# A change to a kernel

A Trainium2 kernel in Tile. Each change is traced through the code before it is run; then its result is given, and at the end why.

## The inputs

From the reference program:

~~~python
kernel_name = 'mk_prb_d1_jaxref_r4_309c20'
def setup_inputs(seed: int=0):
    np.random.seed(seed)
    _w = jnp.asarray
    def _L0_attn_setup():
        import jax, jax.numpy as jnp
        import numpy as np
        B, T, C = (8, 256, 512)
        def wkv(time_decay, time_first, k, v):
            w = -jnp.exp(time_decay)
            u = time_first
            b, t, c = k.shape
            k_t = jnp.transpose(k, (1, 0, 2))
            v_t = jnp.transpose(v, (1, 0, 2))
            def step(carry, kv):
                p, q, o = carry
                kt, vt = kv
                no = jnp.maximum(o, u + kt)
                A = jnp.exp(o - no)
                Bc = jnp.exp(u + kt - no)
                y = (A * p + Bc * vt) / (A * q + Bc)
                no2 = jnp.maximum(w + o, kt)
                A2 = jnp.exp(w + o - no2)
                B2 = jnp.exp(kt - no2)
                return ((A2 * p + B2 * vt, A2 * q + B2, no2), y)
            init = (jnp.zeros((b, c), k.dtype), jnp.zeros((b, c), k.dtype), jnp.full((b, c), -1e+38, k.dtype))
            _, y = jax.lax.scan(step, init, (k_t, v_t))
            return jnp.transpose(y, (1, 0, 2))
        key = jax.random.key(seed)
        k1, k2, k3, k4, k5 = jax.random.split(key, 5)
        x = jax.random.normal(k1, (B, T, C), dtype=jnp.float32)
        W_rvk = jax.random.normal(k2, (3 * C, C), dtype=jnp.float32) / np.sqrt(C).astype(np.float32)
        W_out = jax.random.normal(k3, (C, C), dtype=jnp.float32) / np.sqrt(C).astype(np.float32)
        time_decay = jax.random.normal(k4, (C,), dtype=jnp.float32) * 0.1
        time_first = jax.random.normal(k5, (C,), dtype=jnp.float32) * 0.1
        return {'x': x, 'W_rvk': W_rvk, 'W_out': W_out, 'time_decay': time_decay, 'time_first': time_first}
    _L0_attn_in = _L0_attn_setup()
    def _L0_ffn_setup():
        import jax, jax.numpy as jnp
        import numpy as np
        B, S, H = (2, 512, 512)
        INTER = 256
        N_ROUTED = 8
        ZERO = 4
        TOTAL = N_ROUTED + ZERO
        TOP_K = 2
        SCALE = 1.5
        key = jax.random.key(seed)
        k0, k1, k2, k3, k4, k5 = jax.random.split(key, 6)
        w = 0.02
        return {'hidden_states': jax.random.normal(k0, (B, S, H), jnp.float32), 'classifier_w': jax.random.normal(k1, (TOTAL, H), jnp.float32) * w, 'e_score_correction_bias': jax.random.normal(k2, (TOTAL,), jnp.float32) * w, 'gate_w': jax.random.normal(k3, (N_ROUTED, INTER, H), jnp.float32) * w, 'up_w': jax.random.normal(k4, (N_ROUTED, INTER, H), jnp.float32) * w, 'down_w': jax.random.normal(k5, (N_ROUTED, H, INTER), jnp.float32) * w}
    _L0_ffn_in = _L0_ffn_setup()
    _d = {'L0_attn_x': _L0_attn_in['x'], 'L0_attn_W_rvk': _L0_attn_in['W_rvk'], 'L0_attn_W_out': _L0_attn_in['W_out'], 'L0_attn_time_decay': _L0_attn_in['time_decay'], 'L0_attn_time_first': _L0_attn_in['time_first'], 'L0_ffn_classifier_w': _L0_ffn_in['classifier_w'], 'L0_ffn_e_score_correction_bias': _L0_ffn_in['e_score_correction_bias'], 'L0_ffn_gate_w': _L0_ffn_in['gate_w'], 'L0_ffn_up_w': _L0_ffn_in['up_w'], 'L0_ffn_down_w': _L0_ffn_in['down_w']}
    _x0 = _d['L0_attn_x']
    _d['L0_attn_x'] = jax.random.normal(jax.random.fold_in(jax.random.key(seed), 1), (1, 2048, 512), dtype=_x0.dtype)
    del _x0
    return _d
~~~

## The kernel

This version passes the check below. Lines that stand in the diff are not repeated here, as marked.

~~~python
from contextlib import ExitStack
import numpy as np
import concourse.bass as bass
import concourse.tile as tile
from concourse import mybir
from concourse._compat import with_exitstack
from concourse.masks import make_identity, make_upper_triangular
F32 = mybir.dt.float32
BF16 = mybir.dt.bfloat16
I32 = mybir.dt.int32
U16 = mybir.dt.uint16
AF = mybir.ActivationFunctionType
ALU = mybir.AluOpType
AX = mybir.AxisListType
SP = mybir.EngineType.SP
P = 128
T = 2048
C = 512
CC = C // P
TB = 512
NTB = T // TB
NJ = TB // P
NT = T // P
E = 8
ET = 12
INTER = 256
IC = INTER // P
SCALE = 1.5
EPS = 1e-5
LOW = -3.0e38
O_INIT = -1.0e38
TILES = 25
MAX_TILES = 40
FAR = 8192.0
NV = 5
QW = 32
@with_exitstack
def layer(ctx: ExitStack, tc: tile.TileContext, x, w_rvk, w_out, decay, first, cls, ebias, gu, down, out):
    nc = tc.nc
    def pool(name, bufs, **kw):
# ... lines 41 to 56 stand in the diff
    ps_mm = pool("ps_mm", 2, space=bass.MemoryType.PSUM)
    ps_gu = pool("ps_gu", 2, space=bass.MemoryType.PSUM)
    ps_o = pool("ps_o", 2, space=bass.MemoryType.PSUM)
    ps_tr = pool("ps_tr", 2, space=bass.MemoryType.PSUM)
# ... lines 61 to 70 stand in the diff
            xt[i] = t[:, j, :]
    wrvk_sb = {}
    def load_w(n):
        wrvk_sb[n] = keep.tile([P, CC, C], F32, tag=f"wrvk{n}", name=f"wrvk{n}")
        nc.sync.dma_start(wrvk_sb[n], w_rvk[n])
    load_x(0)
    load_w(2)
    cls_sb = const.tile([P, CC, QW], F32, tag="cls", name="cls_sb")
    nc.sync.dma_start(cls_sb, cls)
    load_x(1)
    load_x(2)
    load_x(3)
    load_w(1)
    load_w(0)
    bias_sb = const.tile([P, ET], F32, tag="bias", name="bias_sb")
    nc.sync.dma_start(bias_sb, ebias.partition_broadcast(P))
    wdec = const.tile([P, CC], F32, tag="wdec", name="wdec")
    nc.sync.dma_start(wdec, decay)
    first_sb = const.tile([P, CC], F32, tag="first", name="first_sb")
    nc.sync.dma_start(first_sb, first)
    wout_sb = keep.tile([P, CC, C], F32, tag="wout", name="wout_sb")
    nc.sync.dma_start(wout_sb, w_out)
    def store_xn(b):
        for j in range(NJ):
            i = b * NJ + j
            nc.sync.dma_start(xs[i * P : (i + 1) * P, :], xt[i])
    blank = basep.tile([P, C], F32, tag="base", name="blank")
    nc.gpsimd.memset(blank, 0.0)
    def begin_output():
        nc.gpsimd.tensor_copy(spare[:, 1:2], mx[:, 0:1])
        for b in range(NTB):
            bs = slice(b * TB, (b + 1) * TB)
            nc.gpsimd.dma_start(out[bs, :], x[bs, :])
        nc.gpsimd.dma_start(out[T:, :], blank)
    ident = const.tile([P, P], F32, tag="ident", name="ident")
    make_identity(nc, ident)
    eps_sb = const.tile([P, 2], F32, tag="eps", name="eps_sb")
    nc.gpsimd.memset(eps_sb[:, 0:1], EPS)
    quarters = const.tile([P, ET], F32, tag="quarters", name="quarters")
    nc.gpsimd.tensor_add(quarters, ident[:, 0:ET], ident[:, QW : QW + ET])
    for q in range(2, CC):
        nc.gpsimd.tensor_add(quarters, quarters, ident[:, q * QW : q * QW + ET])
    before = const.tile([P, P], BF16, tag="before", name="before")
    make_upper_triangular(nc, before, 1.0, diag=False)
    ones = const.tile([P, P], BF16, tag="ones", name="ones")
    nc.gpsimd.memset(ones, 1.0)
# ... lines 117 to 124 stand in the diff
        return t
    lane = iota([P], [[1, P]], 0, "lane", BF16)
    tiles128 = iota([MAX_TILES], [[P, MAX_TILES]], 0, "tiles128", BF16)
    tiles_f = iota([MAX_TILES], [[1, MAX_TILES]], 0, "tiles_f", F32)
    steps = iota([NT], [[P, NT]], 0, "steps", F32)
# ... lines 130 to 135 stand in the diff
    nc.gpsimd.memset(hotb[:, NT, :], 0.0)
    state = []
    for c in range(CC):
        s = const.tile([P, 5], F32, tag=f"state{c}", name=f"state{c}")
        nc.gpsimd.memset(s, 0.0)
        nc.gpsimd.memset(s[:, 0:1], O_INIT)
        state.append(s)
    nc.scalar.activation(eps_sb[:, 1:2], eps_sb[:, 0:1], AF.Sqrt)
    mv = const.tile([P, NT, 2], F32, tag="mv", name="mv")
    rstd = const.tile([P, NT], F32, tag="rstd", name="rstd")
    shift = const.tile([P, NT], F32, tag="shift", name="shift")
    xnT = {}
    pl = ps_o.tile([P, NT, ET], F32, tag="o", name="pl")
    def norm(b):
        js = slice(b * NJ, (b + 1) * NJ)
        for j in range(NJ):
            i = b * NJ + j
            st = small.tile([P, 6], F32, tag="st", name=f"st{i}")
            nc.vector.bn_stats(st, xt[i])
            nc.vector.bn_aggr(mv[:, i, :], st)
        var = mv[:, js, 1]
        ve = small.tile([P, NJ], F32, tag="ve", name=f"ve{b}")
        nc.vector.tensor_scalar_add(ve, var, EPS)
        sd = small.tile([P, NJ], F32, tag="sd", name=f"sd{b}")
        nc.scalar.activation(sd, var, AF.Sqrt, bias=eps_sb[:, 0:1])
        r0 = small.tile([P, NJ], F32, tag="r0", name=f"r0{b}")
        nc.vector.reciprocal(r0, sd)
        sq = small.tile([P, NJ], F32, tag="sq", name=f"sq{b}")
        nc.vector.tensor_mul(sq, r0, r0)
        nc.vector.tensor_mul(sq, sq, ve)
        nc.vector.tensor_scalar(sq, sq, -0.5, 1.5, ALU.mult, ALU.add)
        nc.vector.tensor_mul(rstd[:, js], r0, sq)
        nc.vector.scalar_tensor_tensor(shift[:, js], mv[:, js, 0], -1.0, rstd[:, js], ALU.mult, ALU.mult)
        for j in range(NJ):
            i = b * NJ + j
            t, r = xt[i], rstd[:, i : i + 1]
            if j % 2 == 0:
                nc.vector.tensor_scalar(t, t, mv[:, i, 0:1], r, ALU.subtract, ALU.mult)
            else:
# ... lines 175 to 181 stand in the diff
            else:
                pt = ps_gu.tile([P, TB], F32, tag="gu", name=f"pt{b}_{c}")
            for j in range(NJ):
                nc.tensor.transpose(pt[:, j * P : (j + 1) * P], xt[b * NJ + j][:, c * P : (c + 1) * P], ident)
            nc.scalar.copy(xnT[b][:, c, :], pt)
    lgs = {}
    def logits(b):
        lg = ps_tr.tile([P, TB], F32, tag="tr", name=f"lg{b}")
        for c in range(CC):
            nc.tensor.matmul(
                lg[c * QW : (c + 1) * QW, :],
                cls_sb[:, c, :],
                xnT[b][:, c, :],
                start=True,
                stop=True,
                tile_position=(0, c * QW),
            )
        lgs[b] = rows.tile([P, TB], F32, tag="rb", name=f"lgs{b}")
        nc.scalar.copy(lgs[b], lg)
    def add_quarters(b):
        for j in range(NJ):
            nc.tensor.matmul(
# ... lines 204 to 238 stand in the diff
        nc.vector.tensor_tensor_scan(o2, w.to_broadcast([P, TB]), k, s[:, 0:1], ALU.add, ALU.max)
        a2 = wk.tile([P, TB], F32, tag="a2", name=f"a2{n}")
        nc.vector.scalar_tensor_tensor(a2, o, w, o2, ALU.add, ALU.subtract)
        nc.vector.tensor_sub(b2, k, o2)
        yield
# ... lines 244 to 249 stand in the diff
        nc.vector.tensor_tensor_scan(sq, bs, a2, s[:, 3:4], ALU.add, ALU.mult)
        nc.vector.tensor_mul(bv, b2, v)
        nc.vector.tensor_tensor_scan(sp, bvs, a2, s[:, 4:5], ALU.add, ALU.mult)
        er = kvr[b, c, "r"]
        den = wk1.tile([P, TB], F32, tag="den", name=f"den{n}")
        nc.vector.scalar_tensor_tensor(den, b2, cf, sq, ALU.mult, ALU.add)
        nc.vector.scalar_tensor_tensor(den, er, 1.0, den, ALU.add, ALU.mult)
        num = wk.tile([P, TB], F32, tag="a2", name=f"num{n}")
        nc.vector.scalar_tensor_tensor(num, bv, cf, sp, ALU.mult, ALU.add)
        yield
        if b + 1 < NTB:
# ... lines 261 to 280 stand in the diff
    turn_block(0)
    for b in range(NTB):
        if b + 1 < NTB:
            norm(b + 1)
        fill(1 if b else 2)
        logits(b)
# ... lines 287 to 296 stand in the diff
        return a.unsqueeze(2).to_broadcast([P, NT, ET])
    def per_tile(a, n=ET):
        return a.unsqueeze(1).to_broadcast([P, NT, n])
    mx = narrow("mx")
    nc.vector.tensor_reduce(mx, pl, AX.X, ALU.max)
    probs = wide("probs")
    nc.vector.tensor_tensor(probs, pl, per_expert(mx), ALU.subtract)
    nc.scalar.activation(probs, probs, AF.Exp)
    nc.scalar.activation(wdec, wdec, AF.Exp)
    begin_output()
    sm = narrow("sm")
    nc.vector.tensor_reduce(sm, probs, AX.X, ALU.add)
    nc.vector.reciprocal(sm, sm)
    nc.vector.tensor_tensor(probs, probs, per_expert(sm), ALU.mult)
    biased = wide("biased")
    nc.vector.tensor_tensor(biased, probs, per_tile(bias_sb), ALU.add)
    hot = wide("hot", 2)
    def best(n):
        top = narrow("top")
        nc.vector.tensor_reduce(top, biased, AX.X, ALU.max)
        h = hot[:, n]
        nc.vector.tensor_tensor(h, biased, per_expert(top), ALU.is_equal)
        nc.vector.tensor_tensor(h, h, per_tile(rank), ALU.mult)
        at = narrow("at")
        nc.vector.tensor_reduce(at, h, AX.X, ALU.max)
        nc.vector.tensor_tensor(h, h, per_expert(at), ALU.is_equal)
    best(0)
    nc.vector.scalar_tensor_tensor(biased, hot[:, 0], LOW, biased, ALU.mult, ALU.add)
    best(1)
    nc.vector.tensor_add(hotb[:, :NT, :], hot[:, 0, :, :E], hot[:, 1, :, :E])
    fill(9)
    pc = ps_o.tile([P, NT + 1, E], F32, tag="o", name="pc")
    nc.tensor.matmul(
        pc, ones, hotb[:, NT, :].unsqueeze(1).to_broadcast([P, NT + 1, E]), start=True, stop=False
    )
    for j in range(NT):
        nc.tensor.matmul(
            pc[:, j + 1 :, :],
            ones,
            hotb[:, j, :].unsqueeze(1).to_broadcast([P, NT - j, E]),
            start=False,
# ... lines 338 to 344 stand in the diff
    far = rp.tile([P, 2, NT], F32, tag="far", name="far")
    nc.vector.tensor_scalar(far, real, -FAR, FAR, ALU.mult, ALU.add)
    nc.vector.tensor_tensor(hot, hot, probs.unsqueeze(1).to_broadcast([P, 2, NT, ET]), ALU.mult)
    wts = rp.tile([P, 2, NT], F32, tag="wts", name="wts")
    nc.vector.tensor_reduce(wts, hot[:, :, :, :E], AX.X, ALU.add)
    nc.vector.tensor_scalar_mul(wts, wts, 0.5 * SCALE)
    vals = rp.tile([P, 2, NT, NV], BF16, tag="vals", name="vals")
    nc.vector.tensor_copy(vals[:, :, :, 0], tok_j)
    nc.vector.tensor_copy(vals[:, :, :, 1], tok_p.unsqueeze(1).to_broadcast([P, 2, NT]))
    for n in range(3):
# ... lines 355 to 361 stand in the diff
        steps.unsqueeze(1).to_broadcast([P, E, NT]),
        ALU.is_gt,
    )
    need = rp.tile([P, E], F32, tag="need", name="need")
    nc.vector.tensor_reduce(need, over, AX.X, ALU.add)
    nc.vector.tensor_scalar_max(need, need, 1.0)
    ends = rp.tile([P, E], F32, tag="ends", name="ends")
    nc.vector.tensor_tensor_scan(ends, one8, need, 0.0, ALU.mult, ALU.add)
    base = rp.tile([P, E], F32, tag="base", name="base")
    nc.vector.tensor_sub(base, ends, need)
# ... lines 372 to 378 stand in the diff
    slot = rp.tile([P, 2, NT], F32, tag="slot", name="slot")
    nc.vector.tensor_reduce(slot, picked, AX.X, ALU.add)
    slot_i = const.tile([P, 2, NT], I32, tag="slot_i", name="slot_i")
    nc.vector.tensor_copy(slot_i, slot)
    low_i = rp.tile([P, 2, NT], I32, tag="low_i", name="low_i")
    nc.vector.tensor_single_scalar(low_i, slot_i, P - 1, ALU.bitwise_and)
    low = rp.tile([P, 2, NT], BF16, tag="low", name="low")
    nc.vector.tensor_copy(low, low_i)
    high_b = rp.tile([P, 2, NT], BF16, tag="high_b", name="high_b")
# ... lines 388 to 394 stand in the diff
            ends[:, : E - 1].unsqueeze(1).to_broadcast([P, MAX_TILES, E - 1]),
            ALU.is_ge,
        )
        which = rp.tile([P, MAX_TILES + 1], F32, tag="which", name="which")
        nc.vector.tensor_reduce(which[:, :MAX_TILES], later, AX.X, ALU.add)
        nc.vector.tensor_copy(which[:, MAX_TILES:], ends[:, E - 1 :])
        which_i = const.tile([P, MAX_TILES + 1], I32, tag="which_i", name="which_i")
# ... lines 402 to 408 stand in the diff
        ks = slice(m * NT, (m + 1) * NT)
        nc.vector.tensor_tensor(
            lowhot[:, ks, :],
            lane.unsqueeze(1).to_broadcast([P, NT, P]),
# ... lines 413 to 426 stand in the diff
            vals[:, m].unsqueeze(3).to_broadcast([P, NT, NV, MAX_TILES]),
            ALU.mult,
        )
        for j in range(NT):
            k = m * NT + j
            nc.tensor.matmul(pi, lowhot[:, k, :], tok[:, j], start=(k == 0), stop=(k == NK - 1))
        if m == 0:
            which_i = place_tiles()
            fill(7)
    nc.vector.tensor_scalar_mul(wdec, wdec, -1.0)
    cfac = const.tile([P, CC], F32, tag="cfac", name="cfac")
    nc.vector.tensor_add(cfac, first_sb, wdec)
    nc.scalar.activation(cfac, cfac, AF.Exp)
    zero = rp.tile([P, 2, NT], F32, tag="zero", name="zero")
    nc.vector.tensor_reduce(zero, hot[:, :, :, E:], AX.X, ALU.add)
# ... lines 442 to 448 stand in the diff
    token_i = const.tile([P, MAX_TILES], I32, tag="token_i", name="token_i")
    nc.vector.tensor_scalar(token_i, token, -float(P), 0.0, ALU.add, ALU.max)
    empty = rp.tile([P, MAX_TILES], F32, tag="empty", name="empty")
    nc.vector.tensor_scalar(empty, token, float(P), spare[:, 0:1], ALU.is_lt, ALU.mult)
    to_i = const.tile([P, MAX_TILES], I32, tag="to_i", name="to_i")
    nc.vector.scalar_tensor_tensor(to_i, token, -float(P), empty, ALU.add, ALU.add)
    wplace = const.tile([P, MAX_TILES], F32, tag="wplace", name="wplace")
    nc.vector.tensor_add(wplace, pis[:, 3], pis[:, 4])
    nc.vector.tensor_add(wplace, wplace, pis[:, 2])
    st = {}
    def gather(i, token=token_i):
        xg = gathered.tile([P, C], F32, tag="xg", name=f"xg{i}")
        nc.gpsimd.indirect_dma_start(
            out=xg,
            out_offset=None,
            in_=xs,
            in_offset=bass.IndirectOffsetOnAxis(ap=token[:, i : i + 1], axis=0),
        )
        st[i] = {"xg": xg}
    def fetch(i, which=which_i):
        e = nc.values_load(
            which[0:1, i : i + 1],
            engines=(SP,),
            min_val=0,
# ... lines 473 to 483 stand in the diff
        pt = ps_tr.tile([P, CC, P], F32, tag="tr", name=f"px{i}")
        for c in range(CC):
            nc.tensor.transpose(pt[:, c, :], st[i]["xg"][:, c * P : (c + 1) * P], ident)
        xgT = wk1.tile([P, CC, P], F32, tag="xgT", name=f"xgT{i}")
        nc.scalar.copy(xgT, pt)
        st[i]["xgT"] = xgT
    def flip(i):
        xp = wk1.tile([P, 2, C], U16, tag="xp", name=f"xp{i}")
        nc.scalar.copy(xp, st[i]["xg"].bitcast(U16).rearrange("p (c h) -> p h c", h=2))
        xq = ex_p.tile([P, 2 * CC, P], U16, tag="xq", name=f"xq{i}")
        nc.sync.dma_start_transpose(xq, xp.rearrange("p h c -> p (h c)"))
        st[i]["xq"] = xq
    def unite(i):
        xgT = wk1.tile([P, CC, P], F32, tag="xgT", name=f"xgT{i}")
        nc.scalar.copy(
            xgT.bitcast(U16).rearrange("p c (t h) -> p c t h", h=2),
            st[i]["xq"].rearrange("p (h c) t -> p c t h", h=2),
        )
        st[i]["xgT"] = xgT
    def up(i, cs):
        if 0 in cs:
            st[i]["pg"] = ps_gu.tile([P, 2, INTER], F32, tag="gu", name=f"pg{i}")
        pg = st[i]["pg"]
        for c in cs:
            nc.tensor.matmul(
                pg, st[i]["xgT"][:, c, :], st[i]["w"][:, c, :], start=(c == 0), stop=(c == CC - 1)
            )
    def activate(i):
        pg = st[i]["pg"]
        th = wk1.tile([P, INTER], F32, tag="th", name=f"th{i}")
        nc.scalar.activation(th, pg[:, 0, :], AF.Tanh, scale=0.5)
        nc.vector.scalar_tensor_tensor(th, th, 1.0, pg[:, 0, :], ALU.add, ALU.mult)
        act = ex_p.tile([P, INTER], F32, tag="act", name=f"act{i}")
        nc.vector.tensor_mul(act, th, pg[:, 1, :])
        st[i]["act"] = act
    def turn_act(i):
        pt = ps_tr.tile([P, IC, P], F32, tag="tr", name=f"pa{i}")
        for c in range(IC):
            nc.tensor.transpose(pt[:, c, :], st[i]["act"][:, c * P : (c + 1) * P], ident)
        actT = wk1.tile([P, IC, P], F32, tag="ap", name=f"actT{i}")
        nc.scalar.copy(actT, pt)
        st[i]["actT"] = actT
    def flip_act(i):
        ap = wk1.tile([P, 2, INTER], U16, tag="ap", name=f"ap{i}")
        nc.scalar.copy(ap, st[i]["act"].bitcast(U16).rearrange("p (c h) -> p h c", h=2))
        aq = wk1.tile([P, 2 * IC, P], U16, tag="aq", name=f"aq{i}")
        nc.sync.dma_start_transpose(aq, ap.rearrange("p h c -> p (h c)"))
        st[i]["aq"] = aq
    def unite_act(i):
        actT = wk1.tile([P, IC, P], F32, tag="actT", name=f"actT{i}")
        nc.scalar.copy(
            actT.bitcast(U16).rearrange("p c (t h) -> p c t h", h=2),
            st[i]["aq"].rearrange("p (h c) t -> p c t h", h=2),
        )
        st[i]["actT"] = actT
    def finish(i, weight=wplace, to=to_i):
        po = ps_o.tile([P, C], F32, tag="o", name=f"po{i}")
        for c in range(IC):
            nc.tensor.matmul(
                po, st[i]["actT"][:, c, :], st[i]["d"][:, c, :], start=(c == 0), stop=(c == IC - 1)
            )
        yo = rows.tile([P, C], F32, tag="rb", name=f"yo{i}")
        nc.scalar.activation(yo, po, AF.Identity, scale=weight[:, i : i + 1])
        nc.gpsimd.indirect_dma_start(
            out=out,
            out_offset=bass.IndirectOffsetOnAxis(ap=to[:, i : i + 1], axis=0),
            in_=yo,
            in_offset=None,
            compute_op=ALU.add,
# ... lines 553 to 560 stand in the diff
        if i == n - 1:
# ... lines 562 to 567 stand in the diff
            gather(i + 3)
    def second_half(i, n):
        if i + 1 < n:
            unite(i + 1)
        if i + 2 < n:
# ... lines 573 to 586 stand in the diff
                xrows[i] = t[:, j, :]
            else:
# ... lines 589 to 595 stand in the diff
            nc.sync.dma_start(orows[i], out[i * P : (i + 1) * P, :])
            nc.vector.scalar_tensor_tensor(
                orows[i], xrows[i], zw[:, i : i + 1], orows[i], ALU.mult, ALU.add
            )
# ... lines 600 to 608 stand in the diff
            for c in range(CC):
                nc.tensor.matmul(
                    po,
                    yT[b][:, c, j * P : (j + 1) * P],
                    wout_sb[:, c, :],
                    start=(c == 0),
                    stop=(c == CC - 1),
                )
                yield
            if i in orows:
                nc.vector.tensor_add(orows[i], orows[i], po)
                nc.sync.dma_start(out[i * P : (i + 1) * P, :], orows[i])
            else:
                nc.vector.scalar_tensor_tensor(
                    xrows[i], xrows[i], zw[:, i : i + 1], po, ALU.mult, ALU.add
                )
                nc.gpsimd.dma_start(out[i * P : (i + 1) * P, :], xrows[i], accum_op=ALU.add)
    gather(0)
    gather(1)
# ... lines 628 to 637 stand in the diff
    flip(0)
    flip(1)
    fill(5)
# ... lines 641 to 667 stand in the diff
        plan(4 + spread * (i + 0.6), second_half, i, TILES)
    plan(6 + spread * (TILES - 1), read_xn, NTB - 2)
    plan(7 + spread * TILES, read_xn, NTB - 1)
    plan(4 + spread * TILES, turn_act, TILES - 1)
    plan(7 + spread * TILES, finish, TILES - 1)
    for _, work in sorted(table, key=lambda entry: entry[0]):
        todo = next(work, None)
        if todo:
            todo[0](*todo[1:])
    whole(attention(NTB - 2))
    manual.close()
    count = nc.values_load(
        which_i[0:1, MAX_TILES : MAX_TILES + 1],
        min_val=0,
        max_val=MAX_TILES,
        skip_runtime_bounds_check_because="a sum of E counts of at most 16, with 4096 places in all",
    )
    with tc.If(count > TILES):
        with tc.For_i(TILES, MAX_TILES, 1) as i:
            cols = {}
            for name, a, dt in (
                ("which", which_i, I32), ("token", token_i, I32), ("to", to_i, I32), ("weight", wplace, F32)
            ):
                cols[name] = small.tile([P, 1], dt, tag=f"col_{name}", name=f"col_{name}")
                nc.vector.tensor_copy(cols[name], a[:, bass.ds(i, 1)])
            gather(0, cols["token"])
            fetch(0, cols["which"])
            fetch_down(0)
            turn(0)
            up(0, range(CC))
            activate(0)
            turn_act(0)
            finish(0, cols["weight"], cols["to"])
    read_out(NTB - 1)
    whole(attention(NTB - 1))
def kernel(
    L0_attn_x, L0_attn_W_rvk, L0_attn_W_out, L0_attn_time_decay, L0_attn_time_first,
    L0_ffn_classifier_w, L0_ffn_e_score_correction_bias, L0_ffn_gate_w, L0_ffn_up_w, L0_ffn_down_w,
):
    import concourse.bacc as bacc
    from concourse.bass_utils import run_bass_kernel_spmd
    def arr(a):
        return np.asarray(a)
    def rows(w):
        return arr(w).reshape(-1, CC, P).transpose(2, 1, 0)
    gate = arr(L0_ffn_gate_w).reshape(E, INTER, CC, P).transpose(0, 3, 2, 1)
    up = arr(L0_ffn_up_w).reshape(E, INTER, CC, P).transpose(0, 3, 2, 1)
    laid = {
        "x": arr(L0_attn_x).reshape(T, C),
        "w_rvk": arr(L0_attn_W_rvk).reshape(3, C, CC, P).transpose(0, 3, 2, 1),
        "w_out": rows(L0_attn_W_out),
        "decay": arr(L0_attn_time_decay).reshape(CC, P).T,
        "first": arr(L0_attn_time_first).reshape(CC, P).T,
        "cls": np.pad(rows(L0_ffn_classifier_w), ((0, 0), (0, 0), (0, QW - ET))),
        "ebias": arr(L0_ffn_e_score_correction_bias),
# ... lines 723 to 729 stand in the diff
        arrays[f"in_{name}_dram"] = a
        args.append(
            nc.dram_tensor(f"in_{name}_dram", a.shape, mybir.dt.from_np(a.dtype), kind="ExternalInput").ap()
        )
    args.append(nc.dram_tensor("out_0_dram", (T + P, C), F32, kind="ExternalOutput").ap())
    with tile.TileContext(nc) as tc:
        layer(tc, *args)
    r = run_bass_kernel_spmd(nc, [arrays], core_ids=[0])
    return r.results[0]["out_0_dram"][:T].reshape(1, T, C)
~~~

## The check

Each version is built for the chip and then run in the instruction-level simulator with its race detector on. The run must end, and the outputs must be finite and agree with the reference within bounds. A version can fail by a data race, a semaphore race, a deadlock, NaN or inf, wrong values, a read of memory that it has not written, or a refusal by the build. The simulator fills memory that was never written with NaN and refuses most reads of bytes that still belong to an earlier tile. Tile gives a tile its slot at its first write; tiles of one tag take their slots in the order in which the code first writes them, while other ready work may be reordered; a deadlock over slots is found when the kernel is built. The race detector takes semaphore waits and drains, with what follows from them, as order. Queue order serves between TensorE's matmuls and transposes, except in the row-tile case below; on another engine it does not order a compute instruction's write after an earlier compute instruction's read, whatever the distance. It also counts as data races, when nothing orders them, two engines on one PSUM bank and 32-partition quadrant, reads included; two matmuls from different row tiles of one tiling mode into one bank and quadrant; and two Pool instructions in which different Q7 cores both read or both write the same 16 partitions, the cores being counted from each operand's start partition. A wait on an engine's compute instruction covers its earlier compute instructions. Most reads of SBUF or PSUM bytes last written under another tensor's name are refused, padding included.

## Change 1, to the kernel above

~~~diff
--- before.py
+++ after.py
@@ -41,16 +41,15 @@
         return ctx.enter_context(tc.tile_pool(name=name, bufs=bufs, **kw))
     const = pool("const", 1)
     keep = pool("keep", 1)
-    xyp = pool("xy", 5)
-    ewp = pool("ew", 3)
+    place = pool("place", 1)
+    dwp = pool("dw", 2)
     gathered = pool("gathered", 2)
     wk1 = pool("wk1", 1)
     rows = pool("rows", 3)
-    basep = pool("base", 4)
+    basep = pool("base", 3)
     rp = pool("route", 1)
     small = pool("small", 2)
-    kvp = pool("kv", 5)
-    erp = pool("er", 4)
+    kvrp = pool("kvr", 1)
     wk = pool("wk", 2)
     ex_p = pool("exp", 2)
     dram = pool("dram", 1, space=bass.MemoryType.DRAM)
@@ -61,10 +60,7 @@
     xs = dram.tile([T, C], F32, tag="xs", name="xs")
     xt = {}
     def load_x(b):
-        if b < 3:
-            t = ewp.tile([P, NJ, C], F32, tag="gw", name=f"x{b}")
-        else:
-            t = xyp.tile([P, NJ, C], F32, tag="xy", name=f"x{b}")
+        t = place.tile([P, NJ, C], F32, tag=("s0", "s1", "s6", "s7")[b], name=f"x{b}")
         for j in range(NJ):
             i = b * NJ + j
             nc.sync.dma_start(t[:, j, :], x[i * P : (i + 1) * P, :])
@@ -117,8 +113,19 @@
     rank = const.tile([P, ET], F32, tag="rank", name="rank")
     for n in range(ET):
         nc.gpsimd.memset(rank[:, n : n + 1], float(ET - n))
+    route = place.tile([P, NJ * C], F32, tag="s9", name="route")
+    taken = [0]
+    def carve(dims, dt=F32):
+        n = int(np.prod(dims)) * (2 if dt == BF16 else 4) // 4
+        t = route[:, taken[0] : taken[0] + n]
+        taken[0] += n
+        t = t if dt == F32 else t.bitcast(dt)
+        names = "abc"[: len(dims)]
+        return t.rearrange(
+            f"p ({' '.join(names)}) -> p {' '.join(names)}", **{m: d for m, d in zip(names[1:], dims[1:])}
+        )
     def iota(shape, pattern, cm, tag, dt, base=0):
-        i32 = rp.tile([P, *shape], I32, tag=f"{tag}_i", name=f"{tag}_i")
+        i32 = carve(shape, I32)
         nc.gpsimd.iota(i32, pattern=pattern, base=base, channel_multiplier=cm)
         t = const.tile([P, *shape], dt, tag=tag, name=tag)
         nc.gpsimd.tensor_copy(t, i32)
@@ -130,6 +137,7 @@
     tok_j = iota([2, NT], [[0, 2], [1, NT]], 0, "tok_j", BF16, 1)
     tok_p = iota([1], [[0, 1]], 1, "tok_p", F32)
     spare = iota([2], [[0, 2]], 1, "spare", F32, T + P)
+    taken[0] = 0
     one8 = rp.tile([P, E], F32, tag="one8", name="one8")
     nc.gpsimd.memset(one8, 1.0)
     hotb = rp.tile([P, NT + 1, E], BF16, tag="hotb", name="hotb")
@@ -175,7 +183,7 @@
                 nc.scalar.activation(t, t, AF.Identity, bias=shift[:, i : i + 1], scale=r)
         store_xn(b)
     def turn_block(b):
-        xnT[b] = xyp.tile([P, CC, TB], F32, tag="xy", name=f"xnT{b}")
+        xnT[b] = place.tile([P, CC, TB], F32, tag=f"s{2 + b}", name=f"xnT{b}")
         for c in range(CC):
             if c % 2 == 0:
                 pt = ps_tr.tile([P, TB], F32, tag="tr", name=f"pt{b}_{c}")
@@ -204,35 +212,159 @@
                 pl[:, b * NJ + j, :], lgs[b][:, j * P : (j + 1) * P], quarters, start=True, stop=True
             )
     yT, kvr = {}, {}
-    def project(b, c):
-        n = f"{b}_{c}"
-        for name, m in (("k", 2), ("v", 1), ("r", 0)):
-            ps = ps_mm.tile([P, TB], F32, tag="mm", name=f"p{name}{n}")
-            for k in range(CC):
-                nc.tensor.matmul(
-                    ps,
-                    wrvk_sb[m][:, k, c * P : (c + 1) * P],
-                    xnT[b][:, k, :],
-                    start=(k == 0),
-                    stop=(k == CC - 1),
-                )
-                if k < CC - 1:
-                    yield
-            t = (erp if name == "r" else kvp).tile([P, TB], F32, tag=name, name=f"{name}{n}")
-            if name == "r":
-                nc.scalar.activation(t, ps, AF.Exp, scale=-1.0)
-            else:
-                nc.scalar.copy(t, ps)
-            kvr[b, c, name] = t
+    units = [(b, c) for p in range(0, NTB, 2) for c in range(CC) for b in (p, p + 1)]
+    slots = {"k": [-1] * 5, "v": [-1] * 6, "r": [-1] * 6}
+    def kvr_tile(name, b, c):
+        last = slots[name]
+        n = last.index(min(last))
+        last[n] = units.index((b, c))
+        kvr[b, c, name] = kvrp.tile([P, TB], F32, tag=f"{name}{n}", name=f"{name}{b}_{c}")
+        return kvr[b, c, name]
+    ready = set()
+    wk_t, wv_t = wrvk_sb[2], wrvk_sb[1]
+    a11, a12, a21, a22 = wk_t[:, 0:2], wk_t[:, 2:4], wv_t[:, 0:2], wv_t[:, 2:4]
+    sw = keep.tile([P, 3, 2, C], F32, tag="sw", name="sw")
+    s1, s2, s4 = (sw[:, n] for n in range(3))
+    s3 = a21
+    ts = {}
+    def sum_weights():
+        nc.gpsimd.tensor_add(s1, a21, a22)
+        nc.gpsimd.tensor_sub(s2, s1, a11)
+        nc.gpsimd.tensor_sub(s4, a12, s2)
+        nc.gpsimd.tensor_sub(s3, a11, a21)
+    def sum_x(b, part):
+        b11, b21 = xnT[b][:, 0:2], xnT[b][:, 2:4]
+        b12, b22 = xnT[b + 1][:, 0:2], xnT[b + 1][:, 2:4]
+        t = place.tile([P, 2, 2, TB], F32, tag=f"s{part}", name=f"t{part}_{b}")
+        ts[b, part] = t
+        if part == 0:
+            nc.gpsimd.tensor_sub(t[:, 0], b12, b11)
+            nc.gpsimd.tensor_sub(t[:, 1], b22, t[:, 0])
+        else:
+            nc.gpsimd.tensor_sub(t[:, 0], b22, b12)
+            nc.gpsimd.tensor_sub(t[:, 1], b21, ts[b, 0][:, 1])
+    banks = {}
+    def two(ps, a, x, c, start):
+        for k in range(2):
+            nc.tensor.matmul(
+                ps,
+                a[:, k, c * P : (c + 1) * P],
+                x[:, k],
+                start=(start and k == 0),
+                stop=(k == 1),
+                skip_group_check=True,
+            )
+            if k == 0:
+                yield
+    def bank(pool_, tag, name):
+        banks[name] = pool_.tile([P, TB], F32, tag=tag, name=name)
+        return banks[name]
+    def p1(b, c):
+        ps = bank(ps_mm, "mm", f"px{b}_{c}")
+        yield from two(ps, a11, xnT[b][:, 0:2], c, True)
+        nc.scalar.copy(kvr_tile("v", b, c), ps)
+        yield
+    def p2(b, c):
+        ps = banks[f"px{b}_{c}"]
+        yield from two(ps, a12, xnT[b][:, 2:4], c, False)
+        nc.scalar.copy(kvr_tile("k", b, c), ps)
+        ready.add(("k", b, c))
+        yield
+    def p6(b, c):
+        ps = bank(ps_tr, "tr", f"py{b}_{c}")
+        yield from two(ps, s2, ts[b, 0][:, 1], c, True)
+        if (b, c) == (0, 0):
             yield
+        nc.vector.tensor_add(kvr_tile("k", b + 1, c), kvr[b, c, "v"], ps)
+        if (b, c) != (0, 0):
+            yield
+    def p7(b, c):
+        ps = banks[f"py{b}_{c}"]
+        yield from two(ps, s3, ts[b, 1][:, 0], c, False)
+        nc.vector.tensor_add(kvr_tile("v", b + 1, c), kvr[b, c, "v"], ps)
+        yield
+    def p5(b, c):
+        ps = bank(ps_mm, "mm", f"pz{b}_{c}") if (b, c) < (0, 2) else bank(ps_tr, "tr", f"pz{b}_{c}")
+        yield from two(ps, s1, ts[b, 0][:, 0], c, True)
+        v = kvr[b + 1, c, "v"]
+        nc.vector.tensor_add(v, v, ps)
+        ready.add(("v", b + 1, c))
+        if (b, c) == (0, CC - 1):
+            sum_x(2, 0)
+            sum_x(2, 1)
+        yield
+    def p4(b, c):
+        ps = banks[f"py{b}_{c}"]
+        yield from two(ps, a22, ts[b, 1][:, 1], c, False)
+        v = kvr[b, c, "v"]
+        nc.vector.tensor_add(v, v, ps)
+        ready.add(("v", b, c))
+        yield
+    def p3(b, c):
+        ps = banks[f"pz{b}_{c}"]
+        yield from two(ps, s4, xnT[b + 1][:, 2:4], c, False)
+        k = kvr[b + 1, c, "k"]
+        nc.vector.tensor_add(k, k, ps)
+        ready.add(("k", b + 1, c))
+        yield
+    def r(b, c, h):
+        if h == 0:
+            bank(ps_mm, "mm", f"pr{b}_{c}")
+        ps = banks[f"pr{b}_{c}"]
+        for k in (2 * h, 2 * h + 1):
+            nc.tensor.matmul(
+                ps, wrvk_sb[0][:, k, c * P : (c + 1) * P], xnT[b][:, k, :], start=(k == 0), stop=(k == CC - 1)
+            )
+            if k == CC - 1:
+                nc.scalar.activation(kvr_tile("r", b, c), ps, AF.Exp, scale=-1.0)
+            yield
+    def all_products():
+        rest = iter([r(b, 3, h) for b in (0, 1) for h in (0, 1)])
+        for c in (0, 2):
+            for part in (p1, p2):
+                yield from part(0, c)
+                yield from part(0, c + 1)
+        for c in range(3):
+            for b in (0, 1):
+                yield from r(b, c, 0)
+                yield from r(b, c, 1)
+        for part, c in (
+            (p6, 0), (p6, 1), (p7, 0), (p7, 1), (p4, 0), (p5, 0), (p4, 1), (p3, 0),
+            (p5, 1), (p6, 2), (r, 0), (p3, 1), (p6, 3), (r, 0), (p7, 2), (p7, 3),
+            (p4, 2), (p4, 3), (r, 1), (p5, 2), (r, 1), (p5, 3), (p3, 2),
+        ):
+            yield from next(rest) if part is r else part(0, c)
+        yield from p1(2, 0)
+        yield from r(2, 0, 0)
+        yield from p3(0, 3)
+        for c in range(CC):
+            if c:
+                yield from p1(2, c)
+                yield from r(2, c, 0)
+            yield from p6(2, c)
+            yield from r(2, c, 1)
+            yield from p2(2, c)
+            yield from p7(2, c)
+            yield from r(3, c, 0)
+            yield from p5(2, c)
+            yield from p4(2, c)
+            yield from r(3, c, 1)
+            yield from p3(2, c)
+    products = all_products()
+    done = [0]
+    def fill(n):
+        for _ in range(n):
+            next(products)
+        done[0] += n
     def scan(b, c):
         n = f"{b}_{c}"
         s = state[c]
         w, cf = wdec[:, c : c + 1], cfac[:, c : c + 1]
+        assert ("k", b, c) in ready
         k = kvr[b, c, "k"]
         if c == 0:
-            yT[b] = xyp.tile([P, CC, TB], F32, tag="xy", name=f"yT{b}")
-        obv = wk.tile([P, 3, TB + 1], F32, tag="obv", name=f"obv{n}")
+            yT[b] = place.tile([P, CC, TB], F32, tag=("s8", "s9", "s2", "s3")[b], name=f"yT{b}")
+        obv = wk1.tile([P, 3, TB + 1], F32, tag="obv", name=f"obv{n}")
         nc.vector.tensor_copy(obv[:, :, 0:1], s[:, 0:3].unsqueeze(2))
         o, bs, bvs = (obv[:, m, 0:TB] for m in range(3))
         o2, b2, bv = (obv[:, m, 1 : TB + 1] for m in range(3))
@@ -244,6 +376,7 @@
         nc.scalar.activation(a2, a2, AF.Exp)
         nc.scalar.activation(b2, b2, AF.Exp)
         yield
+        assert ("v", b, c) in ready
         v = kvr[b, c, "v"]
         sums = wk1.tile([P, 2, TB], F32, tag="sums", name=f"sums{n}")
         sq, sp = sums[:, 0, :], sums[:, 1, :]
@@ -261,20 +394,11 @@
             nc.gpsimd.tensor_copy(s[:, 0:3].unsqueeze(2), obv[:, :, TB : TB + 1])
             nc.scalar.copy(s[:, 3:5].unsqueeze(2), sums[:, :, TB - 1 : TB])
         nc.vector.reciprocal(den, den)
-        nc.vector.tensor_mul(yT[b][:, c, :], num, den)
-        yield
-    units = [(b, c) for b in range(NTB) for c in range(CC)]
-    LEAD = 4
+        nc.gpsimd.tensor_mul(yT[b][:, c, :], num, den)
+        yield
     def whole(gen):
         for _ in gen:
             pass
-    def all_products():
-        for u in range(len(units)):
-            yield from project(*units[u])
-    products = all_products()
-    def fill(n):
-        for _ in range(n):
-            next(products, None)
     manual = ExitStack()
     manual.enter_context(tc.manual_schedule())
     norm(0)
@@ -287,10 +411,13 @@
         fill(1 if b else 3)
         if b + 1 < NTB:
             turn_block(b + 1)
+        if b == 0:
+            sum_x(0, 0)
+            sum_x(0, 1)
+            sum_weights()
         add_quarters(b)
     def wide(tag, n=1):
-        shape = [P, NT, ET] if n == 1 else [P, n, NT, ET]
-        return rp.tile(shape, F32, tag=tag, name=tag)
+        return carve([NT, ET] if n == 1 else [n, NT, ET])
     def narrow(tag):
         return rp.tile([P, NT], F32, tag=tag, name=tag)
     def per_expert(a):
@@ -338,7 +465,7 @@
             stop=False,
         )
     nc.tensor.matmul(pc, before, hotb, start=False, stop=True)
-    hot8 = rp.tile([P, 2, NT, E], F32, tag="hot8", name="hot8")
+    hot8 = carve([2, NT, E])
     nc.vector.tensor_copy(hot8, hot[:, :, :, :E])
     real = rp.tile([P, 2, NT], F32, tag="real", name="real")
     nc.vector.tensor_reduce(real, hot8, AX.X, ALU.add)
@@ -355,7 +482,7 @@
         nc.vector.tensor_copy(vals[:, :, :, 2 + n], wts)
         if n < 2:
             nc.vector.tensor_sub(wts, wts, vals[:, :, :, 2 + n])
-    over = rp.tile([P, E, NT], F32, tag="over", name="over")
+    over = carve([E, NT])
     nc.vector.tensor_tensor(
         over,
         pc[:, NT, :].unsqueeze(2).to_broadcast([P, E, NT]),
@@ -372,7 +499,8 @@
     nc.vector.tensor_scalar_mul(base, base, float(P))
     pos = rp.tile([P, NT, E], F32, tag="pos", name="pos")
     nc.vector.tensor_tensor(pos, pc[:, :NT, :], per_tile(base, E), ALU.add)
-    picked = rp.tile([P, 2, NT, E], F32, tag="picked", name="picked")
+    picked_at = taken[0]
+    picked = carve([2, NT, E])
     nc.vector.tensor_tensor(
         picked, hot8, pos.unsqueeze(1).to_broadcast([P, 2, NT, E]), ALU.mult
     )
@@ -388,7 +516,7 @@
     nc.vector.tensor_sub(far, far, low)
     nc.vector.tensor_add(high_b, far, slot)
     def place_tiles():
-        later = rp.tile([P, MAX_TILES, E - 1], F32, tag="later", name="later")
+        later = carve([MAX_TILES, E - 1])
         nc.vector.tensor_tensor(
             later,
             tiles_f.unsqueeze(2).to_broadcast([P, MAX_TILES, E - 1]),
@@ -402,7 +530,8 @@
         nc.vector.tensor_copy(which_i, which)
         return which_i
     NK = 2 * NT
-    lowhot = xyp.tile([P, NK, P], BF16, tag="xy", name="lowhot")
+    lowhot = place.tile([P, NK, P], BF16, tag="s6", name="lowhot")
+    hh = carve([NT, MAX_TILES], BF16)
     pi = ps_o.tile([P, NV, MAX_TILES], F32, tag="o", name="pi")
     fill(15)
     for m in range(2):
@@ -413,14 +542,13 @@
             low[:, m].unsqueeze(2).to_broadcast([P, NT, P]),
             ALU.is_equal,
         )
-        hh = rp.tile([P, NT, MAX_TILES], BF16, tag="hh", name=f"hh{m}")
         nc.vector.tensor_tensor(
             hh,
             tiles128.unsqueeze(1).to_broadcast([P, NT, MAX_TILES]),
             high_b[:, m].unsqueeze(2).to_broadcast([P, NT, MAX_TILES]),
             ALU.is_equal,
         )
-        tok = ewp.tile([P, NT, NV, MAX_TILES], BF16, tag="gw", name=f"tok{m}")
+        tok = place.tile([P, NT, NV, MAX_TILES], BF16, tag=f"s{7 + m}", name=f"tok{m}")
         nc.vector.tensor_tensor(
             tok,
             hh.unsqueeze(2).to_broadcast([P, NT, NV, MAX_TILES]),
@@ -442,7 +570,8 @@
     zw = const.tile([P, NT], F32, tag="zw", name="zw")
     nc.vector.tensor_add(zw, zero[:, 0], zero[:, 1])
     nc.vector.tensor_scalar_mul(zw, zw, SCALE)
-    pis = rp.tile([P, NV, MAX_TILES], F32, tag="pis", name="pis")
+    taken[0] = picked_at
+    pis = carve([NV, MAX_TILES])
     nc.vector.tensor_copy(pis, pi)
     token = rp.tile([P, MAX_TILES], F32, tag="token", name="token")
     nc.vector.scalar_tensor_tensor(token, pis[:, 0], float(P), pis[:, 1], ALU.mult, ALU.add)
@@ -473,11 +602,11 @@
             max_val=E - 1,
             skip_runtime_bounds_check_because="a sum of E - 1 comparisons",
         )
-        w = ewp.tile([P, CC, 2 * INTER], F32, tag="gw", name=f"gw{i}")
+        w = place.tile([P, CC, 2 * INTER], F32, tag=f"s{7 - i % 2}", name=f"gw{i}")
         nc.sync.dma_start(w, gu[bass.ds(e, 1)].rearrange("o p c n -> p (o c) n"))
         st[i].update(w=w, e=e)
     def fetch_down(i):
-        d = ewp.tile([P, IC, C], F32, tag="dw", name=f"dw{i}")
+        d = dwp.tile([P, IC, C], F32, tag="dw", name=f"dw{i}")
         nc.sync.dma_start(d, down[bass.ds(st[i]["e"], 1)].rearrange("o p c n -> p (o c) n"))
         st[i]["d"] = d
     def turn(i):
@@ -553,8 +682,6 @@
         )
         del st[i]
     def first_half(i, n):
-        if i + 2 < n:
-            fetch(i + 2)
         if 0 < i < n - 1:
             flip_act(i - 1)
         up(i, (0, 1))
@@ -562,6 +689,8 @@
             turn_act(i - 1)
         up(i, (2, 3))
         activate(i)
+        if i + 2 < n:
+            fetch(i + 2)
         if i > 1:
             unite_act(i - 2)
         if i + 3 < n:
@@ -573,14 +702,14 @@
             flip(i + 2)
         if i > 1:
             finish(i - 2)
+        if i > 1:
+            fetch_down(i)
         if i == n - 1:
             finish(i - 1)
-        if 2 <= i + 1 < n:
-            fetch_down(i + 1)
     xrows, orows = {}, {}
     def read_xn(b, js=range(NJ)):
         if b >= NTB - 2:
-            t = ewp.tile([P, NJ, C], F32, tag="gw", name=f"xrows{b}")
+            t = place.tile([P, NJ, C], F32, tag=f"s{2 + b}", name=f"xrows{b}")
         for j in js:
             i = b * NJ + j
             if b >= NTB - 2:
@@ -589,7 +718,7 @@
                 xrows[i] = basep.tile([P, C], F32, tag="base", name=f"xrow{i}")
             nc.sync.dma_start(xrows[i], xs[i * P : (i + 1) * P, :])
     def read_out(b):
-        t = xyp.tile([P, NJ, C], F32, tag="xy", name=f"orows{b}")
+        t = place.tile([P, NJ, C], F32, tag="s0", name=f"orows{b}")
         for j in range(NJ):
             i = b * NJ + j
             orows[i] = t[:, j, :]
@@ -600,9 +729,9 @@
     def attention(b, js=range(NJ)):
         for j in js:
             i = b * NJ + j
-            if i < (NTB - 2) * NJ - 2:
+            if b < NTB - 2 and j % 2 == 0:
                 po = ps_tr.tile([P, C], F32, tag="tr", name=f"pw{i}")
-            elif j >= 2 if i in orows else j % 2 == 1:
+            elif j >= 2 if i in orows else b == NTB - 2 and j % 2 == 1:
                 po = ps_mm.tile([P, C], F32, tag="mm", name=f"pw{i}")
             else:
                 po = ps_o.tile([P, C], F32, tag="o", name=f"pw{i}")
@@ -628,10 +757,9 @@
     for i in range(2):
         fetch(i)
         fetch_down(i)
-    fill(2)
     stages = [scan(*u) for u in units]
     next(stages[0])
-    fill(3)
+    fill(5)
     next(stages[0])
     fill(4)
     next(stages[0])
@@ -641,27 +769,39 @@
     next(stages[0])
     gather(2)
     unite(0)
-    UNIT = 19.0
-    after = {12: (0, 0), 13: (0, 1), 18: (0, 2), 19: (0, 3), 32: (1, 0), 33: (1, 1), 40: (1, 2), 41: (1, 3)}
-    groups = 3 * (len(units) - LEAD) - 2 + len(after)
-    total = groups * 3.43 + TILES * 5.2
+    ONE = 0.86
+    left = [products] * (16 * 11 - done[0])
+    def attention_pair(b, j):
+        row, other = attention(b, [j]), attention(b, [j + 1])
+        for n in range(2 * CC):
+            next(row if n < CC else other)
+            if n == 2 * CC - 1:
+                whole(row)
+                whole(other)
+            yield
+    def read_pair(n):
+        read_xn(n // 2, [2 * (n % 2), 2 * (n % 2) + 1])
+    rows2 = [attention_pair(b, j) for b in (0, 1) for j in (0, 2)]
+    total = (len(left) + 4 * 8) * ONE + TILES * 5.2
+    unit = (total + 3) / (len(units) - 2)
     table = []
     def plan(at, what, *args):
         table.append((at, iter([(what, *args)]) if args else what))
     for u in range(1, len(units)):
         for at in (0, 4, 6, 12):
-            plan((u - 1) * UNIT - 7 + at, stages[u])
-    one = total / groups / CC
-    for m in range(groups):
-        if m in after:
-            b, j = after[m]
-            group = attention(b, [j])
-            plan(CC * m * one - 16, read_xn, b, [j])
-            plan(CC * (m + 2 - j % 2) * one + 1, group)
-        else:
-            group = products
-        for k in range(CC):
-            plan((CC * m + k) * one, group)
+            plan((u - 1) * unit - 7 + at, stages[u])
+    end = total - 27
+    for n, m in ((0, 44), (1, 22)):
+        at = len(left) - m + 8 * n
+        left[at:at] = [rows2[n]] * 8
+        plan(at * end / (len(left) + 8 * (1 - n)) - 16, read_pair, n)
+    one = end / len(left)
+    for m, group in enumerate(left):
+        plan(m * one, group)
+    for n, at in ((2, end + 1), (3, end + 14)):
+        plan(at - 16, read_pair, n)
+        for _ in range(8):
+            plan(at, rows2[n])
     spread = (total - 12) / TILES
     for i in range(TILES):
         plan(4 + spread * i, first_half, i, TILES)
@@ -723,7 +863,7 @@
         "gu": np.concatenate([gate, up], axis=3),
         "down": arr(L0_ffn_down_w).reshape(E, C, IC, P).transpose(0, 3, 2, 1),
     }
-    nc = bacc.Bacc("TRN2", target_bir_lowering=False, num_devices=1)
+    nc = bacc.Bacc("TRN2", target_bir_lowering=False, num_devices=1, dynamic_dma_scratch_size=4096)
     arrays, args = {}, []
     for name, a in laid.items():
         a = np.ascontiguousarray(a)
~~~

### Trace

1. The hunks in order:
   - Pools: `place` (bufs 1, tags s0..s9), `dw` 2, `base` 4→3, `kvr` 1.
   - `load_x` takes s0, s1, s6, s7.
   - `route` (s9) with `carve` replaces several `rp` tiles; `taken` resets to 0.
   - `xnT` takes s2..s5.
   - k and v become seven products per pair of blocks, with sums on Pool; `yT` takes s8, s9, s2, s3; `obv` drops to one slot; the `yT` product moves to Pool.
   - `sum_x` and `sum_weights` are called at b=0.
   - `hot8`, `over`, `picked`, `later`, `hh` and `pis` are carved; `lowhot` s6, `tok` s7/s8, `gw` s7/s6.
   - `fetch` and `fetch_down` move later; `xrows` s4/s5, `orows` s0.
   - Attention banks and the plan table change; DMA scratch becomes 4096.

2. Is the algebra right? `p1` leaves A11·B11 in v(b). `p2` continues that bank: k(b)=P1+P2. `p6` gives k(b+1)=P1+P6, `p7` v(b+1)=P1+P6+P7, `p5` adds P5 to that v. `p4` uses T4=B21−T2, so v(b)=P1+P6+P7+P4. `p3` adds P5+P3 to k(b+1). These are the four Winograd blocks. `s3` overwrites `a21` only after `s1` read it; a21 is used nowhere else. The algebra holds.

3. Does a bank read between products spoil accumulation? `two(..., start)` starts only the bank's first matmul; the later product has start=False. By the Trainium skill's PSUM page, a matmul without the first flag adds where the bit is set, engine reads leave bits alone, and a synchronised read in mid-group is allowed. Each bank holds one group in one Tile tile, so reader and next writer are ordered. Closed.

4. Fill counts. Every part is 2 steps, 88 a pair, 176=16·11. Routing fills: 5+2+2+2=11, then 9, 15, 7: 42, which ends at `p6(0,0)`'s matmuls, its add deferred to step 43. Then 5, 4, 5: 56, leaving 120. `("k",0,0)` is ready by step 6. `("v",0,0)` is ready at `p4(0,0)`, step 50; the third `next(stages[0])` comes after step 51. Passes.

5. Slots of k/v/r. k(1,1) at step 44 takes k(0,0)'s slot; scan(0,0) read k before its first yield, already issued. With total 260.7, unit 18.84, end 233.7, one 1.7185: k(1,3) at step 66 (t 15.5) takes unit 2's slot, consumed at 11.8. Middle: k(2,0), step 98 (t 70), takes unit 4's, consumed at 49.5. Last: k(2,3), step 164 (t 211), takes unit 10's, read at 162.6. v(2,3) at t 184 takes unit 8's, read at 131. Assertions: unit 15 needs k(3,3), step 176, t 232, against 256.8. All in order.

6. PSUM slots. tr holds py0 and py1 over steps 41–54; `p6(0,2)` starts at 59. pz2 and pz3 occupy tr to 92; `p6(2,0)` starts at 93. In pair two tr holds py and pz only, and mm holds px and pr. The first attention insertion, index 76, falls after step 132, a unit boundary. The second, index 114 with 8 attention entries ahead, falls after step 162: py(2,3) in tr and px(2,3) in mm are live, pz is not. The row takes the second tr bank and the odd row one ps_o bank, so `finish` keeps the other. No cycle.

7. place slots. t0/t1 replace x0/x1 after `turn_block(1)`. t0_2 is written after `p5(0,3)`'s matmuls, the last read of t0_0, and every `p4` is earlier. yT[2] (t≈137) follows all reads of xnT[0] (by step 86). yT[3] follows `p3(0,3)`, step 92. xrows2 and xrows3 come at 244.8 and 255.7, after xnT[2] and xnT[3] are done (step 176, t 232). gw1 follows lowhot, gw0 tok0, yT[0] tok1. `fetch(i+2)` follows `up(i)`. Closed.

8. carve. The iotas use 259 words. After the reset: probs 0, biased 192, hot 384, hot8 768, over 1024, picked 1152, hh 1408, later 1728 to 2008, within 2048. `pis` covers 1152..1352, where picked is dead after `slot`. All under the one name `route`, each written before read, overlaps visible to Tile. Nothing stale.

9. base with three slots. `read_pair(3)` is planned at end−2, attention pair 2 at end+1. Rows 4, 5, 6 and 7 would need four slots, so row 7's load waits for row 4's release, which is written later. Does that deadlock? Row 4's release needs PE, DVE and a Pool DMA. Before it PE has `up(23)`, whose weights and transposed rows were issued before t 231; ACT's `unite_act(21)` needs `flip_act(21)`, also earlier. Nothing there waits on SP behind row 7's load. Passing code has the same shape: `flip_act(i-1)` writes one-slot `aq` before `unite_act(i-2)`, later in `first_half`, reads the earlier one. SP waits, no circle; closed for a per-engine order.

10. Space, bytes: place 81920, keep 45056, dw 8192, gathered 4096, rows 6144, base 6144, kvr 34816, wk1 20512, wk 4096, exp 6144: 217120. const about 3808, rp 2912, small 576: 224416. The Trainium skill's SBUF page gives 224 KiB active less the descriptor scratch; with 4096, about 225,100 are usable. It fits by about 700. Whether the smaller ring suffices for the Pool DMAs, the Trainium skill does not settle.

11. Engine legality. Pool adds, subtracts and the `yT` multiply touch SBUF only, from partition 0, so each core keeps its own partitions. PSUM adds are on DVE with one PSUM input. `LEAD` and `UNIT` have no printed use left.

12. Weighing: no certain fault. The riskiest new access is row 7's load into a three-slot `base`; it is closed by attention pair 2 needing nothing behind it on SP. The margin of about 700 bytes and the small DMA scratch come next. A pass is the forecast, with a slot deadlock or a build refusal as the remaining risk.

Verdict before the run: it passes the check (chance of passing: 75 in 100).

### Result

The version passed the check. It also gave the right result on a Trainium2 chip.

## Why change 1 passed

A near version deadlocked:

~~~text
DeadlockException: Deadlock detected!
Tile k1_1_774 (needed by I-775, InstTensorTensor from kernel.py::269) is waiting for a slot of tag 'k0' of pool 'kvr' (bufs=1); all of that tag's slots are held by k0_0_403.
If the tiles on a line above must be live at the same time, raise bufs= for their tag or give some of them another tag.
  line 856, in kernel: with tile.TileContext(nc) as tc:
~~~

From that version to this one (the hunks that bear on the fault; 10 others are left out):

~~~diff
--- before.py
+++ after.py
@@ -743,8 +758,7 @@
         fetch(i)
         fetch_down(i)
-    fill(2)
     stages = [scan(*u) for u in units]
     next(stages[0])
-    fill(3)
+    fill(5)
     next(stages[0])
     fill(4)
~~~

The riskiest place is the k slot that `k(1,1)` reuses. The four `p2` calls and `p6(0, 0)` fill all five k slots. So `n = last.index(min(last))` gives `k(1,1)` the slot of `k(0,0)`, tag `k0`. The fills before the scans sum to 42 steps, and `p6(0, 1)` performs its add at step 44.

This version starts `next(stages[0])` before any further fill. All of that scan's reads of `k` come before its first `yield`, the last of them `nc.vector.tensor_sub(b2, k, o2)`. They are therefore written ahead of the add, and the slot can be released.

The near version ran `fill(2)` first. Steps 43 and 44 then placed that add ahead of the scan's reads under `tc.manual_schedule()`. The message names this wait: `k1_1_774`, needed by an `InstTensorTensor`, wants `k0`, which `k0_0_403` holds. The add waits for a release that depends on reads behind it on the vector engine.

Removing `fill(2)` and making `fill(3)` into `fill(5)` keeps the same number of steps and turns the order round. That explanation comes from the code and the message. The other differing hunks are not printed, so the step numbers given for the near version take its order of products to be the one printed for this version.

The trace in hindsight. The forecast was right. Step 5 decided it: `k(1,1)` at step 44 takes the slot of `k(0,0)`, whose reads are already issued; step 4 supplied the counts 42 and 56. 

Step 5 names r in its heading but works out only k and v. A recount closes it: the last early one, `r(1,3)`, lands at step 82 in the slot of `r(1,0)`, read by then.

The result settles the doubts left open in steps 9 and 10: row 7's load into three `base` slots makes no deadlock, the space fits, and `dynamic_dma_scratch_size=4096` sufficed in these runs. Step 10's const, route and small totals were given without their terms.

To carry over. When a manual schedule reuses tile slots by hand, count the generator steps up to the write that takes an old slot, and check that every read of the slot's former tile is written before it, or at least waits for nothing behind that write, above all on the same in-order engine.
